# A change to a kernel

A Trainium2 kernel in raw Bass. Each change is traced through the code before it is run; then its result is given, and at the end why.

## The inputs

From the reference program:

~~~python
kernel_name = 'mk_adaln_attn_ffn_d1_seqx_r8_3b5f33'
~~~

The reference program's inputs, by name, type and shape:

~~~text
x: float32 [32, 128, 128]
cond_512: float32 [32, 64]
L0_cond_weight: float32 [128, 128]
L0_cond_bias: float32 [128]
L0_cond_affine_w: float32 [128, 64]
L0_cond_affine_b: float32 [128]
L0_attn_Wq: float32 [128, 1024]
L0_attn_Wk: float32 [128, 256]
L0_attn_Wv: float32 [128, 256]
L0_attn_Wpost: float32 [1024, 128]
L0_cond2_k_aff_w: float32 [128, 64]
L0_cond2_k_aff_b: float32 [128]
L0_cond2_k_w: float32 [128, 128]
L0_cond2_k_b: float32 [128]
L0_cond2_o_aff_w: float32 [128, 64]
L0_cond2_o_aff_b: float32 [128]
L0_cond2_o_w: float32 [128, 128]
L0_cond2_o_b: float32 [128]
L0_ffn_gate_w: float32 [8, 128]
L0_ffn_W1: float32 [8, 128, 128]
L0_ffn_b1: float32 [8, 128]
L0_ffn_W2: float32 [8, 128, 128]
L0_ffn_b2: float32 [8, 128]
~~~

## The kernel

This version passes the check below. Parts that the changes do not touch are left out, as marked.

~~~python
from contextlib import ExitStack
import numpy as np
import concourse.bass as bass
from concourse import mybir
F32 = mybir.dt.float32
BF16 = mybir.dt.bfloat16
I32 = mybir.dt.int32
ALU = mybir.AluOpType
ACT = mybir.ActivationFunctionType
AX = mybir.AxisListType
P = 128
BATCH = 32
TOKENS = BATCH * P
COND = 64
GROUPS, HPG, KEY = 4, 4, 64
HEADS = GROUPS * HPG
CHUNKS = HEADS * KEY // P
MH, MD = 16, 8
SHIFTS = MH // 2 + 1
EXPERTS = 8
CAP = int(1.25 * TOKENS / EXPERTS)
QUAD = 4
QUADS = BATCH // QUAD
CLAMP = 256.0
EPS = 1e-8
KEY_SCALE = 1.0 / KEY ** 0.5
MIX_SCALE = 1.0 / MD ** 0.5
EARLY, RECENT = range(BATCH - QUAD), range(BATCH - QUAD, BATCH)
LOOP_FROM, LOOP_TO = 4, BATCH - 2
def build(nc, xT, condT, aff_wT, aff_b, mod_wT, mod_b, wq, wk, wv, wpost, gate_wT,
          w1, b1T, w2, b2, out):
    ctx = ExitStack()
    with ctx:
        def sb(name, shape, dt=F32):
            return ctx.enter_context(nc.sbuf_tensor(name, shape, dt))
        def pb(name, shape, dt=F32):
            return ctx.enter_context(nc.psum_tensor(name, shape, dt))
        def sem(name):
            return ctx.enter_context(nc.semaphore(name))
        x_all = sb("x_all", [P, TOKENS])
        tok_all = sb("tok_all", [P, TOKENS])
        acc_all = sb("acc_all", [P, BATCH, P])
        logits = sb("logits", [P, BATCH, EXPERTS])
        ident = sb("ident", [P, P])
# ... lines 45 to 55 left out
        gate_sb = sb("gate_sb", [P, EXPERTS])
# ... lines 57 to 76 left out
        row_max = sb("row_max", [P, P])
# ... lines 78 to 121 left out
        bank_s = pb("bank_s", [P, HPG, P])
        bank_t = [pb(f"bank_t{i}", [P, HPG, P]) for i in range(2)]
        bank_a = [pb(f"bank_a{i}", [P, 512]) for i in range(2)]
        misc = [pb(f"misc{i}", [P, QUAD, P]) for i in range(3)]
# ... lines 126 to 128 left out
        def att_bank(g):
            return bank_a[g % 2][:, 0:HPG * (KEY + 1)].rearrange("p (w e) -> p w e", e=KEY + 1)
# ... lines 131 to 134 left out
        s_const, s_blank, s_zero = sem("const"), sem("blank"), sem("zero")
# ... lines 136 to 140 left out
        s_s_mm, s_max, s_t_mm, s_prob = sem("s_mm"), sem("max"), sem("t_mm"), sem("prob")
        s_av_mm, s_rden, s_att = sem("av_mm"), sem("rden"), sem("att")
        s_neg_mm, s_neg = sem("neg_mm"), sem("neg")
# ... lines 144 to 150 left out
        s_o_mm, s_tok, s_log_mm, s_log = (sem("o_mm"), sem("tok"),
                                                      sem("log_mm"), sem("log"))
# ... lines 153 to 157 left out
        ROUTE_STEPS = {}
        def n(b):
            return b + 1
        def need(eng, s, v):
            if not (isinstance(v, int) and v <= 0):
                eng.wait_ge(s, v)
        def has(b):
            return not isinstance(b, int) or 0 <= b < BATCH
        def bank_users(bank, s):
            a, c, h, d = s + 1, s - 1, s - 2, s - 3
            return ((("q0", a, [(s_q, 2 * a + 1)]), ("q1", a, [(s_q, 2 * a + 2)]),
                     ("kv", a, [(s_v, n(a)), (s_k, 4 * n(a))]), ("y", a + 1, [(s_y_raw, n(a + 1))])),
                    (("att0", c, [(s_attT, 2 * c + 1)]), ("neg", s, [(s_neg, n(s))]), ("kx", c, [(s_kxT, n(c))]),
                     ("kxn", c, [(s_kx2, n(c))]), ("o", d, [(s_tok, n(d))])),
                    (("att1", c, [(s_attT, 2 * c + 2)]), ("post", c, [(s_x1T, n(c))]), ("mix", d, [(s_mixT, n(d))])))[bank]
        def bank_free(eng, bank, s, use):
            now = bank_users(bank, s)
            at = [u[0] for u in now].index(use)
            for _, b, readers in (*reversed(now[:at]), *reversed(bank_users(bank, s - 1))):
                if has(b):
                    for sm, v in readers:
                        eng.wait_ge(sm, v)
                    return
        def slots(eng, slot):
            for s in range(-2, LOOP_FROM):
                slot(s, s % 2)
            with eng.Fori(LOOP_FROM // 2, LOOP_TO // 2) as two:
                slot(two * 2, 0)
                slot(two * 2 + 1, 1)
            for s in range(LOOP_TO, BATCH + 3):
                slot(s, s % 2)
        def s_is(s, number):
            return isinstance(s, int) and s == number
        def late(s):
            return isinstance(s, int) and s > BATCH
        def col(b):
            return bass.ds(b * P, P)
        block = ctx.enter_context(nc.Block())
        @block.vector
        def _(dve):
            V = nc.vector
# ... lines 199 to 201 left out
            V.memset(v1[:, :, :, :], 1.0).then_inc(s_zero, 1)
            V.memset(row_max[:, :], 0.0).then_inc(s_zero, 1)
            dve.wait_ge(s_ld_modw, 16)
            V.tensor_tensor(modw_sq[:, :, :], modw_sb[:, :, :], modw_sb[:, :, :], ALU.mult).then_inc(s_sq, 1)
# ... lines 206 to 220 left out
            dve.wait_ge(s_zero, 5)
            def group_max(s, g):
                dve.wait_ge(s_s_mm, 4 * s + g + 1)
                need(dve, s_neg_mm, n(s - 1))
                V.tensor_reduce(row_max[:, HPG * g:HPG * (g + 1)], bank_s[:, :, :], AX.X,
                                ALU.max).then_inc(s_max, 1)
            def invert(s, g):
                dve.wait_ge(s_av_mm, 4 * s + g + 1)
                need(dve, s_att, 4 * s + g - 1)
                V.reciprocal(recip_den[:, g % 2, :].unsqueeze(2), att_bank(g)[:, :, KEY:KEY + 1]).then_inc(s_rden, 1)
            def normalise(s, g):
                need(dve, s_attT_mm, 2 * n(s - 1))
                dve.wait_ge(s_rden, 4 * s + g + 1)
                V.tensor_tensor(att[:, HPG * g:HPG * (g + 1), :], att_bank(g)[:, :, 0:KEY],
                                recip_den[:, g % 2, :].unsqueeze(2).to_broadcast([P, HPG, KEY]),
                                ALU.mult).then_inc(s_att, 1)
            steps = [0]
            def step(ins):
                steps[0] += 1
                ins.then_inc(s_rt, 1)
                dve.wait_ge(s_rt, steps[0])
                return steps[0]
            def over_e(t):
                return t.unsqueeze(2).to_broadcast([P, t.shape[1], EXPERTS])
            def over_t(t, tiles=range(BATCH)):
                return t[:, :].unsqueeze(1).to_broadcast([P, len(tiles), EXPERTS])
            def part(t, tiles):
                return t[:, tiles[0]:tiles[-1] + 1]
            def first_choice(tiles):
                lg, rs, cd, fi = (part(t, tiles) for t in (logits, rest, cand, first))
                top, key_ = part(r_max, tiles), part(r_key, tiles)
                step(V.tensor_reduce(top, lg, AX.X, ALU.max))
                ROUTE_STEPS["exp", tiles[0]] = step(V.tensor_tensor(rs, lg, over_e(top), ALU.subtract))
                step(V.scalar_tensor_tensor(out=cd, in0=rs, scalar=0.0, in1=over_t(rank8, tiles),
                                            op0=ALU.is_equal, op1=ALU.mult))
                step(V.tensor_reduce(key_, cd, AX.X, ALU.max))
                step(V.tensor_tensor(fi, over_t(rank8, tiles), over_e(key_), ALU.is_equal))
            def second_choice(tiles, exps):
                rs, cd, fi, ch, gt = (part(t, tiles) for t in (rest, cand, first, chosen, gates))
                top, key_ = part(r_max, tiles), part(r_key, tiles)
                dve.wait_ge(s_rt_exp, exps)
                step(V.scalar_tensor_tensor(out=rs, in0=fi, scalar=-2.0, in1=gt, op0=ALU.mult, op1=ALU.add))
                step(V.tensor_reduce(top, rs, AX.X, ALU.max))
                step(V.tensor_tensor(cd, rs, over_e(top), ALU.is_equal))
                step(V.tensor_tensor(cd, cd, over_t(rank8, tiles), ALU.mult))
                step(V.tensor_reduce(key_, cd, AX.X, ALU.max))
                step(V.tensor_tensor(ch, over_t(rank8, tiles), over_e(key_), ALU.is_equal))
                step(V.tensor_tensor(ch, ch, fi, ALU.add))
            def slot(s, j):
                a, c, h, d = s + 1, s - 1, s - 2, s - 3
                A, B, C, H, D = has(a), has(s), has(c), has(h), has(d)
                ja, jc, jh, jd = 1 - j, 1 - j, j, 1 - j
                if B:
                    group_max(s, 3)
                if A:
                    dve.wait_ge(s_yT, n(a))
                    V.tensor_tensor(x_all[:, col(a)], x_all[:, col(a)], yT[:, :], ALU.add).then_inc(s_xy, 1)
                if D:
                    dve.wait_ge(s_weight, n(d))
                    need(dve, s_mix, n(d - 1))
                    V.tensor_tensor(mix_lo[:, :, :].rearrange("p r (h e) -> p r h e", e=MD),
                                    weight[:, jd, 0:MH // 2, :].unsqueeze(3).to_broadcast([P, MH // 2, MH, MD]),
                                    bass.AP(kx2, jd * 2 * P, [[4 * P, P], [MD, MH // 2], [MD, MH], [1, MD]]),
                                    ALU.mult).then_inc(s_lo, 1)
                if D:
                    V.tensor_reduce(h_den[:, :], weight[:, jd, :, :].rearrange("p r h -> p h r"), AX.X,
                                    ALU.add).then_inc(s_hden, 1)
                    dve.wait_ge(s_lo, 4 * d + 1)
                    V.tensor_tensor(mix_lo[:, 0:4, :], mix_lo[:, 0:4, :], mix_lo[:, 4:8, :], ALU.add).then_inc(s_lo, 1)
                if C:
                    dve.wait_ge(s_post_mm, n(c))
                    dve.wait_ge(s_xy, n(c))
                    V.tensor_tensor(x_all[:, col(c)], misc[2][:, 0, :], x_all[:, col(c)], ALU.add).then_inc(s_x1T, 1)
                if D:
                    dve.wait_ge(s_hden, n(d))
                    V.reciprocal(h_rden[:, :], h_den[:, :]).then_inc(s_hrden, 1)
                    dve.wait_ge(s_lo, 4 * d + 2)
# ... lines 298 to 300 left out
                def mixed():
                    if D:
                        dve.wait_ge(s_lo, 4 * d + 4)
                        dve.wait_ge(s_hi, 4 * d + 4)
                        V.tensor_tensor(mix_sum[:, :], mix_lo[:, 0, :], mix_hi[:, 0, :], ALU.add).then_inc(s_msum, 1)
                        dve.wait_ge(s_hrden, n(d))
                        dve.wait_ge(s_msum, n(d))
                        need(dve, s_mixT_mm, n(d - 1))
                        V.tensor_tensor(mix[:, :].rearrange("p (h e) -> p h e", e=MD),
                                        mix_sum[:, :].rearrange("p (h e) -> p h e", e=MD),
                                        h_rden[:, :].unsqueeze(2).to_broadcast([P, MH, MD]), ALU.mult).then_inc(s_mix, 1)
                def head_scores():
                    if H:
                        dve.wait_ge(s_pair, n(h))
                        need(dve, s_shifted, n(h - 1))
                        V.tensor_reduce(score[:, 0:SHIFTS, 0:MH], pair[:, :, :].rearrange("p r (h e) -> p r h e", e=MD),
                                        AX.X, ALU.add).then_inc(s_score, 1)
                    if H:
                        dve.wait_ge(s_score, n(h))
                        V.tensor_copy(score[:, 1:MH // 2, MH:2 * MH], score[:, 1:MH // 2, 0:MH]).then_inc(s_twice, 1)
                    if H:
                        dve.wait_ge(s_twice, n(h))
                        top = MH // 2 - 1
                        V.tensor_copy(score[:, SHIFTS:MH, 0:MH],
                                      bass.AP(score, top * (2 * MH - 1) + MH,
                                              [[2 * MH * MH, P], [-(2 * MH - 1), top], [1, MH]])).then_inc(s_mirror, 1)
                    if H:
                        dve.wait_ge(s_mirror, n(h))
                        V.tensor_reduce(h_max[:, :], score[:, :, 0:MH].rearrange("p r h -> p h r"), AX.X,
                                        ALU.max).then_inc(s_hmax, 1)
                    if H:
                        dve.wait_ge(s_hmax, n(h))
                        need(dve, s_weight, n(h - 1))
                        V.tensor_tensor(shifted[:, :, :], score[:, :, 0:MH],
                                        h_max[:, :].unsqueeze(1).to_broadcast([P, MH, MH]),
                                        ALU.subtract).then_inc(s_shifted, 1)
                if late(s):
                    head_scores()
                    mixed()
                    if s == BATCH + 1:
                        dve.wait_ge(s_log, 1)
                        dve.wait_ge(s_const, 3)
                        first_choice(EARLY)
                    else:
                        second_choice(EARLY, 1)
                else:
                    mixed()
                    head_scores()
                if A:
                    dve.wait_ge(s_k, 4 * n(a))
                    need(dve, s_s_mm, 4 * n(a - 2))
                    V.tensor_copy(k16[:, ja, :, :, :], k_pad[:, ja, :, :, :]).then_inc(s_k16, 1)
                if B:
                    invert(s, 0)
                if B:
                    normalise(s, 0)
                if B:
                    invert(s, 1)
                if A:
                    group_max(a, 0)
                if B:
                    normalise(s, 1)
                if A:
                    group_max(a, 1)
                if B:
                    invert(s, 2)
                if A:
                    group_max(a, 2)
                if B:
                    normalise(s, 2)
                if has(a + 1):
                    dve.wait_ge(s_y_raw, n(a + 1))
                    need(dve, s_kv_mm, n(a))
                    need(dve, s_xy, n(a))
                    V.tensor_scalar(yT[:, :], y_raw[:, :], CLAMP, -CLAMP, ALU.min, ALU.max).then_inc(s_yT, 1)
                if B:
                    invert(s, 3)
                if B:
                    normalise(s, 3)
            slots(dve, slot)
            dve.wait_ge(s_log, 2)
            first_choice(RECENT)
            second_choice(RECENT, 2)
            ROUTE_STEPS["count"] = step(V.tensor_reduce(count[:, :], chosen[:, :, :].rearrange("p t e -> p e t"),
                                                        AX.X, ALU.add))
            step(V.tensor_reduce(r_key[:, :], gates[:, :, :], AX.X, ALU.add))
            step(V.reciprocal(r_max[:, :], r_key[:, :]))
            step(V.tensor_tensor(gates[:, :, :], gates[:, :, :], over_e(r_max[:, :]), ALU.mult))
            step(V.tensor_tensor(gates[:, :, :], gates[:, :, :], chosen[:, :, :], ALU.mult))
            dve.wait_ge(s_cnt_mm, 1)
            step(V.tensor_scalar(keep[:, :], misc[0][:, 0, 0:EXPERTS], float(CAP), None, ALU.is_le))
# ... lines 392 to 407 left out
            runs = dve.value_load(n_run[0:1, 0:1], min_val=2, max_val=EXPERTS - 1)
            dve.wait_ge(s_x1n, QUADS)
            for q in range(QUADS):
                dve.wait_ge(s_b2_mm, q + 1)
                t = acc_all[:, q * QUAD:(q + 1) * QUAD, :]
                V.tensor_tensor(t, t, bank_b[q % len(bank_b)], ALU.add).then_inc(s_b2, 1)
            dve.wait_ge(s_b2, QUADS)
            with dve.Fori(0, runs) as k:
                with dve.Fori(0, QUADS // 2) as two:
                    q = two * 2
                    for i in range(2):
                        dve.wait_ge(s_gate_now, k + 1)
                        dve.wait_ge(s_e_mm, k * QUADS + q + i + 1)
                        for t in range(QUAD):
                            tile = (q + i) * QUAD + t
# ... lines 423 to 427 left out
        def _(sp):
# ... lines 429 to 439 left out
            sp.dma_start(wpost_sb[:, :, :], wpost.rearrange("(c k) n -> k c n", k=P)).then_inc(s_ld_post, 16)
            sp.dma_start(gate_sb[:, :], gate_wT).then_inc(s_ld_post, 16)
            sp.dma_start(w1_sb[:, :, :], w1.rearrange("e h f -> h e f")).then_inc(s_ld_ffn, 16)
            sp.dma_start(w2_sb[:, :, :], w2.rearrange("e h f -> h e f")).then_inc(s_ld_ffn, 16)
# ... lines 444 to 448 left out
            before_last = sp.value_load(n_run[0:1, 1:2], min_val=1, max_val=EXPERTS - 1)
            for q in range(QUADS):
                sp.wait_ge(s_e, before_last * (QUADS * QUAD) + (q + 3) * QUAD)
                sp.dma_start(out[q * QUAD * P:(q + 1) * QUAD * P, :].rearrange("(t p) c -> p t c", p=P),
                             acc_all[:, q * QUAD:(q + 1) * QUAD, :]).then_inc(s_out, 16)
            sp.wait_ge(s_out, 16 * QUADS)
        @block.tensor
        def _(pe):
            mm = nc.tensor.matmul
            pe.wait_ge(s_ld_mod, 64)
            for m in range(3):
                last = mm(misc[0][:, 0, m * BATCH:(m + 1) * BATCH], affw_sb[:, m, :], cond_sb[:, :],
                          start=(m == 0), stop=True, skip_group_check=True)
            last.then_inc(s_style_mm, 1)
            pe.wait_ge(s_sq, 2)
            for m in range(3):
                last = mm(misc[1][:, 0, m * BATCH:(m + 1) * BATCH], modw_sq[:, m, :], style_sq[:, m, :],
                          start=(m == 0), stop=True, skip_group_check=True)
            last.then_inc(s_power_mm, 1)
            pe.wait_ge(s_power, 1)
            pe.wait_ge(s_const, 2)
            pe.wait_ge(s_ld_qkv, 48)
            def scores(s, j, g):
                need(pe, s_max, 4 * s + g)
                for i in range(2):
                    last = mm(bank_s[:, 2 * i:2 * i + 2, :], q16[:, j, 2 * g + i, :],
                              k16[:, j, g, :, :], start=(i == 0), stop=True, skip_group_check=True)
                last.then_inc(s_s_mm, 1)
            def scores_t(s, j, g):
                need(pe, s_prob, 4 * s + g - 1)
                for par in range(2):
                    mm(bank_t[g % 2][:, par:HPG:2, :], k_pad[:, j, g, par, :],
                       qT[:, j, 2 * g:2 * g + 2, :], start=(par == 0), stop=False, skip_group_check=True)
                for w in range(HPG):
                    last = mm(bank_t[g % 2][:, w, :], pick[:, HPG * g + w, :], neg_max[:, :],
                              start=False, stop=True, skip_group_check=True)
                last.then_inc(s_t_mm, 1)
            def attend(s, j, g):
                pe.wait_ge(s_prob, 4 * s + g + 1)
                need(pe, s_att, 4 * s + g - 1)
                for w in range(HPG):
                    last = mm(att_bank(g)[:, w, :], prob[:, g % 2, w, :], v1[:, j, g, :],
                              start=(w == 0), stop=True, skip_group_check=True)
                last.then_inc(s_av_mm, 1)
            def queries(b, half):
                for c in range(4 * half, 4 * half + 4):
                    last = mm(misc[0][:, c % 4, :], wq_sb[:, c * P:(c + 1) * P], yT[:, :],
                              start=(c % 4 == 0), stop=True, skip_group_check=True)
                last.then_inc(s_q_mm, 1)
            def att_transpose(b, half):
                pe.wait_ge(s_att, 4 * b + 2 * half + 2)
                for c in range(4 * half, 4 * half + 4):
                    last = nc.tensor.transpose(misc[1 + half][:, c % 4, :],
                                               att[:, 2 * c:2 * c + 2, :].rearrange("p h e -> p (h e)"),
                                               ident[:, :])
                last.then_inc(s_attT_mm, 1)
            half_early = len(EARLY) // 2
            def gate_logits(tiles):
                pe.wait_ge(s_tok, tiles[-1] + 1)
                for b in tiles:
                    last = mm(bank_s[:, :, :].rearrange("p w f -> p (w f)")[:, b * EXPERTS:(b + 1) * EXPERTS],
                              tok_all[:, col(b)], gate_sb[:, :], start=(b == 0), stop=True, skip_group_check=True)
                last.then_inc(s_log_mm, 1)
            def x1_transpose(quads):
                pe.wait_ge(s_x1T, BATCH)
                for q in quads:
                    need(pe, s_x1n, q - 3)
                    for t in range(QUAD):
                        last = nc.tensor.transpose(bank_x[q % 4][:, t, :], x_all[:, col(q * QUAD + t)], ident[:, :])
                    last.then_inc(s_x1n_mm, 1)
            def slot(s, j):
                a, c, h, d = s + 1, s - 1, s - 2, s - 3
                A, B, C, H, D = has(a), has(s), has(c), has(h), has(d)
                ja = 1 - j
                if s_is(s, BATCH + 1):
                    x1_transpose(range(QUADS // 2, QUADS))
                if C:
                    bank_free(pe, 1, s, "att0")
                    att_transpose(c, 0)
                if B:
                    scores(s, j, 3)
                if C:
                    bank_free(pe, 2, s, "att1")
                    att_transpose(c, 1)
                if A:
                    pe.wait_ge(s_yT, n(a))
                    queries(a, 0)
                if B:
                    bank_free(pe, 1, s, "neg")
                    pe.wait_ge(s_max, 4 * s + 4)
                    nc.tensor.transpose(misc[1][:, 0, :], row_max[:, :], ident[:, :]).then_inc(s_neg_mm, 1)
                if C:
                    if isinstance(s, int) and c == 0:
                        pe.wait_ge(s_ld_post, 32)
                    pe.wait_ge(s_attT, 2 * n(c))
                    for k in range(CHUNKS):
                        last = mm(misc[2][:, 0, :], wpost_sb[:, k, :], attT[:, k, :],
                                  start=(k == 0), stop=(k == CHUNKS - 1))
                    last.then_inc(s_post_mm, 1)
                if s_is(s, BATCH):
                    gate_logits(EARLY[half_early:])
                if B:
                    pe.wait_ge(s_neg, n(s))
                    scores_t(s, j, 0)
                if A:
                    bank_free(pe, 0, s, "q1")
                    queries(a, 1)
                if C:
                    bank_free(pe, 1, s, "kx")
                    pe.wait_ge(s_x1s, n(c))
                    mm(misc[1][:, 0, :], modw_sb[:, 1, :], x1s[:, :], start=True, stop=True).then_inc(s_kx_mm, 1)
                if B:
                    scores_t(s, j, 1)
                if C:
                    pe.wait_ge(s_kxT, n(c))
                    nc.tensor.transpose(misc[1][:, 0, :], kxT[:, :], ident[:, :]).then_inc(s_kxn_mm, 1)
                if D:
                    bank_free(pe, 2, s, "mix")
                    pe.wait_ge(s_mix, n(d))
                    nc.tensor.transpose(misc[2][:, 0, :], mix[:, :], ident[:, :]).then_inc(s_mixT_mm, 1)
                if A:
                    bank_free(pe, 0, s, "kv")
                    for i in range(2):
                        mm(misc[0][:, i, :], wk_sb[:, i * P:(i + 1) * P], yT[:, :],
                           start=(i == 0), stop=True, skip_group_check=True)
                    mm(misc[0][:, 2:4, :].rearrange("p a f -> p (a f)"), yT[:, :], wv_sb[:, :], start=False,
                       stop=True, skip_group_check=True).then_inc(s_kv_mm, 1)
                if B:
                    attend(s, j, 0)
                if D:
                    bank_free(pe, 1, s, "o")
                    pe.wait_ge(s_mixT, n(d))
                    mm(misc[1][:, 0, :], modw_sb[:, 2, :], mixT[:, :], start=True, stop=True).then_inc(s_o_mm, 1)
                if B:
                    scores_t(s, j, 2)
                if B:
                    attend(s, j, 1)
                if A:
                    pe.wait_ge(s_q16, n(a))
                    pe.wait_ge(s_k16, n(a))
                    scores(a, ja, 0)
                if B:
                    scores_t(s, j, 3)
                if s_is(s, BATCH - 1):
                    pe.wait_ge(s_max, 4 * BATCH)
                    gate_logits(EARLY[:half_early])
                if A:
                    scores(a, ja, 1)
                if B:
                    attend(s, j, 2)
                if A:
                    scores(a, ja, 2)
                if has(a + 1):
                    bank_free(pe, 0, s, "y")
                    pe.wait_ge(s_xs, n(a + 1))
                    mm(misc[0][:, 0, :], modw_sb[:, 0, :], xs[:, j, :], start=True, stop=True).then_inc(s_y_mm, 1)
                if B:
                    attend(s, j, 3)
                if s_is(s, BATCH):
                    x1_transpose(range(QUADS // 2))
                if s_is(s, BATCH + 2):
                    gate_logits(RECENT)
            slots(pe, slot)
            pe.wait_ge(s_log, 2)
            pe.wait_ge(s_rt, ROUTE_STEPS["count"])
            mm(misc[0][:, 0, 0:EXPERTS], ones[:, :], count[:, :], start=True, stop=True).then_inc(s_cnt_mm, 1)
            pe.wait_ge(s_rt, ROUTE_STEPS["gates"])
            for i in range(2):
                src = gates[:, i * 16:(i + 1) * 16, :].rearrange("p t e -> p (t e)")
                last = nc.tensor.transpose(misc[1][:, i, :], src, ident[:, :])
            last.then_inc(s_gT_mm, 1)
            pe.wait_ge(s_gT, 1)
            pe.wait_ge(s_x1n, QUADS)
            pe.wait_ge(s_ld_ffn, 16 * (3 + P // EXPERTS))
            for q in range(QUADS):
                need(pe, s_b2, q - len(bank_b) + 1)
                i = q * QUAD
                mm(bank_b[q % len(bank_b)], gatesT[:, i // 16, :],
                   b2_rows[:, i % 16:i % 16 + QUAD, :],
                   start=True, stop=True).then_inc(s_b2_mm, 1)
            def hidden(q, i):
                mm(bank_t[i][:, :, :], w1_now[:, :], tok_all[:, bass.ds(q * QUAD * P, QUAD * P)],
                   start=True, stop=True).then_inc(s_h_mm, 1)
            def output(k, q, i):
                pe.wait_ge(s_w2_now, k + 1)
                pe.wait_ge(s_h, k * QUADS + q + 1)
                pe.wait_ge(s_e, (k * QUADS + q + 1) * QUAD)
                for t in range(QUAD):
                    last = mm(bank_e[i][:, t, :], hT[:, i, t * P:(t + 1) * P],
                              w2_run[:, bass.ds(k, 1), :].rearrange("p a f -> p (a f)"),
                              start=(t == 0), stop=True, skip_group_check=True)
                last.then_inc(s_e_mm, 1)
            pe.wait_ge(s_tok, BATCH)
            pe.wait_ge(s_rt, ROUTE_STEPS["n"])
# ... lines 643 to 646 left out
            with pe.Fori(0, runs) as k:
                with pe.Fori(0, QUADS // 2 - 1) as two:
                    for i in range(2):
                        output(k, two * 2 + i, i)
                        hidden(two * 2 + (2 + i), i)
                for i in range(2):
                    output(k, QUADS - 2 + i, i)
                pe.wait_ge(s_w1, k + 2)
                for i in range(2):
                    hidden(i, i)
        @block.scalar
        def _(act):
            def f(out_, in_, func=ACT.Copy, **kw):
                return nc.scalar.activation(out_, in_, func, **kw)
# ... lines 661 to 670 left out
            def exp_scores(s, g):
                act.wait_ge(s_t_mm, 4 * s + g + 1)
                need(act, s_av_mm, 4 * s + g - 1)
                f(prob[:, g % 2, :, :], bank_t[g % 2][:, :, :], ACT.Exp, scale=KEY_SCALE).then_inc(s_prob, 1)
            def copy_q(b, j, half):
                act.wait_ge(s_q_mm, 2 * b + half + 1)
                need(act, s_t_mm, 4 * n(b - 2))
                need(act, s_q16, n(b - 2))
                f(qT[:, j, 4 * half:4 * half + 4, :], misc[0][:, :, :]).then_inc(s_q, 1)
            def copy_att(b, half):
                need(act, s_post_mm, n(b - 1))
                act.wait_ge(s_attT_mm, 2 * b + half + 1)
                f(attT[:, 4 * half:4 * half + 4, :], misc[1 + half][:, :, :]).then_inc(s_attT, 1)
            def route_exp(tiles):
                act.wait_ge(s_rt, ROUTE_STEPS["exp", tiles[0]])
                f(gates[:, tiles[0]:tiles[-1] + 1, :], rest[:, tiles[0]:tiles[-1] + 1, :], ACT.Exp).then_inc(s_rt_exp, 1)
            def copy_logits(tiles, products):
                act.wait_ge(s_log_mm, products)
                cols = slice(tiles[0] * EXPERTS, (tiles[-1] + 1) * EXPERTS)
                f(logits[:, tiles[0]:tiles[-1] + 1, :].rearrange("p t e -> p (t e)"),
                  bank_s[:, :, :].rearrange("p w f -> p (w f)")[:, cols]).then_inc(s_log, 1)
            def copy_x1(quads):
                for q in quads:
                    act.wait_ge(s_x1n_mm, q + 1)
                    f(acc_all[:, q * QUAD:(q + 1) * QUAD, :], bank_x[q % 4]).then_inc(s_x1n, 1)
            def slot(s, j):
                a, c, h, d = s + 1, s - 1, s - 2, s - 3
                A, B, C, H, D = has(a), has(s), has(c), has(h), has(d)
                ja, jc, jh, jd = 1 - j, 1 - j, j, 1 - j
                def head_weights():
                    if H:
                        act.wait_ge(s_shifted, n(h))
                        need(act, s_mix, n(h - 2))
                        need(act, s_hi, 4 * n(h - 2))
                        f(weight[:, jh, :, :], shifted[:, :, :], ACT.Exp, scale=MIX_SCALE).then_inc(s_weight, 1)
                if s_is(s, BATCH + 2):
                    route_exp(EARLY)
                if late(s):
                    head_weights()
                if s_is(s, BATCH + 1):
                    copy_x1(range(QUADS // 2, QUADS))
                if C:
                    copy_att(c, 0)
                    copy_att(c, 1)
                if A:
                    copy_q(a, ja, 0)
                if B:
                    act.wait_ge(s_neg_mm, n(s))
                    need(act, s_t_mm, 4 * n(s - 1))
                    f(neg_max[:, :], misc[1][:, 0, :], scale=-1.0).then_inc(s_neg, 1)
                if C:
                    act.wait_ge(s_x1T, n(c))
                    need(act, s_kx_mm, n(c - 1))
                    act.wait_ge(s_demod, 5)
                    f(x1s[:, :], x_all[:, col(c)], scale=style[:, 1, bass.ds(c, 1)]).then_inc(s_x1s, 1)
                if B:
                    exp_scores(s, 0)
                if A:
                    copy_q(a, ja, 1)
                if C:
                    act.wait_ge(s_kx_mm, n(c))
                    need(act, s_kxn_mm, n(c - 1))
                    act.wait_ge(s_demod, 5)
                    f(kxT[:, :], misc[1][:, 0, :], ACT.Identity, scale=demod[:, 1, bass.ds(c, 1)],
                      bias=modb_sb[:, 1:2]).then_inc(s_kxT, 1)
                if B:
                    exp_scores(s, 1)
                if C:
                    act.wait_ge(s_kxn_mm, n(c))
                    need(act, s_lo, 4 * n(c - 2))
                    need(act, s_hi, 4 * n(c - 2))
# ... lines 742 to 748 left out
                if A:
# ... lines 750 to 752 left out
                    for src in range(2):
                        for par in range(2):
                            f(k_pad[par * KEY:(par + 1) * KEY, ja, src:GROUPS:2, par, :],
                              misc[0][src * KEY:(src + 1) * KEY, 0:2, :]).then_inc(s_k, 1)
                if A:
                    act.wait_ge(s_q, 2 * n(a))
                    need(act, s_s_mm, 4 * n(a - 2))
                    f(q16[:, ja, :, :], qT[:, ja, :, :]).then_inc(s_q16, 1)
                if not late(s):
                    head_weights()
                if A:
                    need(act, s_av_mm, 4 * n(a - 2))
                    f(v1[:, ja, :, 0:KEY],
                      misc[0][:, 2:4, :].rearrange("p a (g e) -> p (a g) e", e=KEY)).then_inc(s_v, 1)
                if B:
                    exp_scores(s, 2)
                if D:
                    act.wait_ge(s_o_mm, n(d))
                    act.wait_ge(s_demod, 5)
                    f(tok_all[:, col(d)], misc[1][:, 0, :], ACT.Identity, scale=demod[:, 2, bass.ds(d, 1)],
                      bias=modb_sb[:, 2:3]).then_inc(s_tok, 1)
                if B:
                    exp_scores(s, 3)
                if has(a + 1):
                    act.wait_ge(s_y_mm, n(a + 1))
                    need(act, s_yT, n(a))
                    act.wait_ge(s_demod, 5)
                    f(y_raw[:, :], misc[0][:, 0, :], ACT.Identity, scale=demod[:, 0, bass.ds(a + 1, 1)],
                      bias=modb_sb[:, 0:1]).then_inc(s_y_raw, 1)
                if s_is(s, BATCH):
                    copy_logits(EARLY, 2)
                    copy_x1(range(QUADS // 2))
                if s_is(s, BATCH + 2):
                    copy_logits(RECENT, 3)
            slots(act, slot)
            route_exp(RECENT)
            act.wait_ge(s_gT_mm, 1)
            f(gatesT[:, :, :], misc[1][:, 0:2, :]).then_inc(s_gT, 1)
            def set_expert(k, e):
                f(gate_run[:, bass.ds(k, 1), :].rearrange("p a t -> p (a t)"),
                  gates[:, :, bass.ds(e, 1)].rearrange("p t a -> p (t a)")).then_inc(s_gate_now, 1)
                f(w2_run[:, bass.ds(k, 1), :], w2_sb[:, bass.ds(e, 1), :]).then_inc(s_w2_now, 1)
            def set_hidden(e):
                f(b1_now[:, :], b1_sb[:, bass.ds(e, 1)]).then_inc(s_b1, 1)
                f(w1_now[:, :], w1_sb[:, bass.ds(e, 1), :].rearrange("p a f -> p (a f)")).then_inc(s_w1, 1)
            def relu(count, i):
                act.wait_ge(s_h_mm, count)
                f(hT[:, i, :], bank_t[i][:, :, :].rearrange("p t f -> p (t f)"), ACT.Relu,
                  bias=b1_now[:, :]).then_inc(s_h, 1)
# ... lines 802 to 810 left out
            with act.Fori(0, runs) as k:
                e = act.value_load(order[0:1, bass.ds(k + 1, 1)], min_val=0, max_val=EXPERTS - 1)
                set_expert(k + 1, e)
                with act.Fori(0, QUADS // 2 - 1) as two:
                    for i in range(2):
                        relu(k * QUADS + two * 2 + (3 + i), i)
                act.wait_ge(s_h, k * QUADS + QUADS)
                act.wait_ge(s_demod, 5)
                set_hidden(e)
                act.wait_ge(s_b1, k + 2)
                for i in range(2):
                    relu(k * QUADS + (QUADS + 1 + i), i)
        @block.gpsimd
        def _(pool):
            G = nc.gpsimd
            G.memset(ident[:, :], 0.0).then_inc(s_blank, 1)
            G.memset(pick[:, :, :], 0.0).then_inc(s_blank, 1)
            pool.wait_ge(s_blank, 2)
            G.affine_select(out=ident[:, :], in_=ident[:, :], compare_op=ALU.not_equal, fill=1.0, base=0,
                            pattern=[[-1, P]], channel_multiplier=1).then_inc(s_const, 1)
            G.affine_select(out=pick[:, :, :], in_=pick[:, :, :], compare_op=ALU.not_equal, fill=1.0, base=0,
                            pattern=[[-1, HEADS], [0, P]], channel_multiplier=1).then_inc(s_const, 1)
            pool.wait_ge(s_style, 3)
            def slot(s, j):
                a, c, h, d = s + 1, s - 1, s - 2, s - 3
                A, B, C, H, D = has(a), has(s), has(c), has(h), has(d)
                ja, jc, jh, jd = 1 - j, 1 - j, j, 1 - j
                def xs_of(b, jb):
                    need(pool, s_y_mm, n(b - 2))
                    pool.wait_ge(s_style, 3)
                    G.tensor_tensor(xs[:, jb, :], x_all[:, col(b)],
                                    style[:, 0, bass.ds(b, 1)].to_broadcast([P, P]), ALU.mult).then_inc(s_xs, 1)
                if D:
# ... lines 844 to 867 left out
                if isinstance(s, int) and s == 0:
                    for e in range(EXPERTS):
                        G.memset(index8[:, e:e + 1], float(e))
                        last = G.memset(rank8[:, e:e + 1], float(EXPERTS - e))
                    last.then_inc(s_const, 1)
            slots(pool, slot)
_INS = ("xT", "condT", "aff_wT", "aff_b", "mod_wT", "mod_b", "wq", "wk", "wv", "wpost", "gate_wT",
        "w1", "b1T", "w2", "b2")
def kernel(x, cond_512, L0_cond_weight, L0_cond_bias, L0_cond_affine_w, L0_cond_affine_b, L0_attn_Wq,
# ... lines 877 to 894 left out
    ins = [nc.dram_tensor(f"in_{k}", arrays[k].shape, mybir.dt.from_np(arrays[k].dtype),
                          kind="ExternalInput").ap() for k in _INS]
    out = nc.dram_tensor("out", (TOKENS, P), F32, kind="ExternalOutput").ap()
# ... lines 898 to 901 left out
~~~

## The check

Each version is built for the chip and then run in the instruction-level simulator with its race detector on. The run must end, and the outputs must be finite and agree with the reference within bounds. A version can fail by a data race, a semaphore race, a deadlock, NaN or inf, wrong values, a read of memory that it has not written, or a refusal by the build. The simulator fills memory that was never written with NaN and refuses most reads of bytes that still belong to an earlier tile. The race detector takes semaphore waits and drains, with what follows from them, as order. Queue order serves between TensorE's matmuls and transposes, except in the row-tile case below; on another engine it does not order a compute instruction's write after an earlier compute instruction's read, whatever the distance. It also counts as data races, when nothing orders them, two engines on one PSUM bank and 32-partition quadrant, reads included; two matmuls from different row tiles of one tiling mode into one bank and quadrant; and two Pool instructions in which different Q7 cores both read or both write the same 16 partitions, the cores being counted from each operand's start partition. A wait on an engine's compute instruction covers its earlier compute instructions. Most reads of SBUF or PSUM bytes last written under another tensor's name are refused, padding included.

## Change 1, to the kernel above

~~~diff
--- before.py
+++ after.py
@@ -334,14 +334,14 @@
                         V.tensor_tensor(shifted[:, :, :], score[:, :, 0:MH],
                                         h_max[:, :].unsqueeze(1).to_broadcast([P, MH, MH]),
                                         ALU.subtract).then_inc(s_shifted, 1)
+                if s_is(s, BATCH + 2):
+                    dve.wait_ge(s_log, 1)
+                    dve.wait_ge(s_const, 3)
+                    first_choice(EARLY)
                 if late(s):
                     head_scores()
                     mixed()
-                    if s == BATCH + 1:
-                        dve.wait_ge(s_log, 1)
-                        dve.wait_ge(s_const, 3)
-                        first_choice(EARLY)
-                    else:
+                    if s == BATCH + 2:
                         second_choice(EARLY, 1)
                 else:
                     mixed()
@@ -364,19 +364,19 @@
                     group_max(a, 1)
                 if B:
                     invert(s, 2)
+                if B:
+                    normalise(s, 2)
+                if B:
+                    invert(s, 3)
                 if A:
                     group_max(a, 2)
                 if B:
-                    normalise(s, 2)
+                    normalise(s, 3)
                 if has(a + 1):
                     dve.wait_ge(s_y_raw, n(a + 1))
                     need(dve, s_kv_mm, n(a))
                     need(dve, s_xy, n(a))
                     V.tensor_scalar(yT[:, :], y_raw[:, :], CLAMP, -CLAMP, ALU.min, ALU.max).then_inc(s_yT, 1)
-                if B:
-                    invert(s, 3)
-                if B:
-                    normalise(s, 3)
             slots(dve, slot)
             dve.wait_ge(s_log, 2)
             first_choice(RECENT)
@@ -521,7 +521,9 @@
                 A, B, C, H, D = has(a), has(s), has(c), has(h), has(d)
                 ja = 1 - j
                 if s_is(s, BATCH + 1):
-                    x1_transpose(range(QUADS // 2, QUADS))
+                    gate_logits(EARLY[half_early:])
+                if s_is(s, BATCH + 2):
+                    gate_logits(RECENT[:-1])
                 if C:
                     bank_free(pe, 1, s, "att0")
                     att_transpose(c, 0)
@@ -545,8 +547,6 @@
                         last = mm(misc[2][:, 0, :], wpost_sb[:, k, :], attT[:, k, :],
                                   start=(k == 0), stop=(k == CHUNKS - 1))
                     last.then_inc(s_post_mm, 1)
-                if s_is(s, BATCH):
-                    gate_logits(EARLY[half_early:])
                 if B:
                     pe.wait_ge(s_neg, n(s))
                     scores_t(s, j, 0)
@@ -589,29 +589,29 @@
                     scores(a, ja, 0)
                 if B:
                     scores_t(s, j, 3)
-                if s_is(s, BATCH - 1):
-                    pe.wait_ge(s_max, 4 * BATCH)
-                    gate_logits(EARLY[:half_early])
                 if A:
                     scores(a, ja, 1)
                 if B:
                     attend(s, j, 2)
+                if B:
+                    attend(s, j, 3)
                 if A:
                     scores(a, ja, 2)
                 if has(a + 1):
                     bank_free(pe, 0, s, "y")
                     pe.wait_ge(s_xs, n(a + 1))
                     mm(misc[0][:, 0, :], modw_sb[:, 0, :], xs[:, j, :], start=True, stop=True).then_inc(s_y_mm, 1)
-                if B:
-                    attend(s, j, 3)
                 if s_is(s, BATCH):
+                    pe.wait_ge(s_max, 4 * BATCH)
+                    gate_logits(EARLY[:half_early])
+                if s_is(s, BATCH + 2):
+                    gate_logits(RECENT[-1:])
                     x1_transpose(range(QUADS // 2))
-                if s_is(s, BATCH + 2):
-                    gate_logits(RECENT)
             slots(pe, slot)
             pe.wait_ge(s_log, 2)
             pe.wait_ge(s_rt, ROUTE_STEPS["count"])
             mm(misc[0][:, 0, 0:EXPERTS], ones[:, :], count[:, :], start=True, stop=True).then_inc(s_cnt_mm, 1)
+            x1_transpose(range(QUADS // 2, QUADS))
             pe.wait_ge(s_rt, ROUTE_STEPS["gates"])
             for i in range(2):
                 src = gates[:, i * 16:(i + 1) * 16, :].rearrange("p t e -> p (t e)")
@@ -704,11 +704,10 @@
                         need(act, s_hi, 4 * n(h - 2))
                         f(weight[:, jh, :, :], shifted[:, :, :], ACT.Exp, scale=MIX_SCALE).then_inc(s_weight, 1)
                 if s_is(s, BATCH + 2):
+                    copy_logits(EARLY, 2)
                     route_exp(EARLY)
                 if late(s):
                     head_weights()
-                if s_is(s, BATCH + 1):
-                    copy_x1(range(QUADS // 2, QUADS))
                 if C:
                     copy_att(c, 0)
                     copy_att(c, 1)
@@ -779,13 +778,11 @@
                     act.wait_ge(s_demod, 5)
                     f(y_raw[:, :], misc[0][:, 0, :], ACT.Identity, scale=demod[:, 0, bass.ds(a + 1, 1)],
                       bias=modb_sb[:, 0:1]).then_inc(s_y_raw, 1)
-                if s_is(s, BATCH):
-                    copy_logits(EARLY, 2)
-                    copy_x1(range(QUADS // 2))
                 if s_is(s, BATCH + 2):
-                    copy_logits(RECENT, 3)
+                    copy_logits(RECENT, 4)
             slots(act, slot)
             route_exp(RECENT)
+            copy_x1(range(QUADS))
             act.wait_ge(s_gT_mm, 1)
             f(gatesT[:, :, :], misc[1][:, 0:2, :]).then_inc(s_gT, 1)
             def set_expert(k, e):
~~~

### Trace

1. The diff, hunk by hunk.
- DVE, late slots: `first_choice(EARLY)` with `dve.wait_ge(s_log, 1)` moves from slot 33 to the head of slot 34. It touches logits, rest, cand, first and s_rt.
- DVE, tail of the slot: new order invert 2, normalise 2, invert 3, `group_max(a, 2)`, normalise 3, yT. It touches recip_den, bank_a, bank_s, s_rden, s_att and s_max.
- PE, slot heads: `x1_transpose(4..7)` leaves slot 33. `gate_logits(EARLY[half_early:])` enters slot 33 and `gate_logits(RECENT[:-1])` enters slot 34. They touch bank_s and s_log_mm.
- PE, mid slot 32: the old second gate product is removed.
- PE, tail: `gate_logits(EARLY[:half_early])` moves from slot 31 to the end of slot 32, attend 3 goes before `scores(a, ja, 2)`, and the end of slot 34 gets `gate_logits(RECENT[-1:])` and `x1_transpose(0..3)`.
- PE, after the slots: `x1_transpose(4..7)` follows the count product.
- ACT: `copy_logits(EARLY, 2)` moves from the end of slot 32 to the head of slot 34. `copy_logits(RECENT, ...)` now waits for 4. Both copy_x1 calls become `copy_x1(range(QUADS))` after `route_exp(RECENT)`.

2. DVE tail against PE tail, middle trip s=10, a=11. Can the new order cycle?
- PE issues scores(11,1), which needs s_max 45 from group_max(11,0).
- attend(10,2) needs s_prob 43 and s_att 41. attend(10,3) needs s_prob 44 and s_att 42, which is normalise(10,1).
- scores(11,2) needs s_max 46, from group_max(11,1).
- DVE issues normalise 1, group_max(11,1), invert 2 (s_av_mm 43), normalise 2, invert 3 (s_av_mm 44), then group_max(11,2), which waits s_s_mm 47.
- PE raises s_av_mm to 44 before scores(11,2), so invert 3 does not wait on anything behind it. exp_scores(10,3) on ACT needs s_t_mm 44 and s_av_mm 42, both earlier on PE. No cycle appears in the printed lines.

3. Does invert 3 overwrite recip_den half 1 too early? It has `need(dve, s_att, 4 * s + g - 1)`, that is 42, so normalise(10,1) has completed. attend(10,3) writes bank_a[1] after the same value. In the next slot attend(11,1) needs s_att 44. `scores(a, ja, 2)` overwrites bank_s only after s_max 46. At s=-1 there is no B, so group_max(0,0..2) runs without an invert or normalise; for s=31 there is no A, so attend 3 and invert 3 stand alone. This part closes.

4. Gate products. EARLY is 0..27 and half_early is 14. All products lie in bank_s, columns 8b to 8b+7; bank_s is `[P, HPG, P]` in F32, 512 words, one whole bank.
- Product 1: end of slot 32, `pe.wait_ge(s_max, 4 * BATCH)` = 128 closes the last DVE read of bank_s. s_tok ≥ 14 holds already.
- Product 2: head of slot 33, tiles 14..27, s_tok ≥ 28. Slot 32 wrote token 29, so s_tok reaches 30 before this needs anything new.
- Product 3: head of slot 34, tiles 28, 29, 30, s_tok ≥ 31. ACT's slot 33 has d=30 and gives 31.
- Product 4: end of slot 34, tile 31, s_tok ≥ 32, from d=31 in slot 34.
The s_log_mm values are therefore 1, 2, 3, 4, and `copy_logits(RECENT, 4)` matches. Only b=0 has start=True, so the later tiles find clear bits in their own columns and overwrite, as the Trainium skill's PSUM page describes.

5. Who keeps PE off bank_s while ACT reads it? The first read is `copy_logits(EARLY, 2)` at the head of ACT's slot 34. Its only wait is `act.wait_ge(s_log_mm, products)` with 2; it reads columns 0..223 on all partitions and raises s_log to 1.
Product 3 writes columns 224..247 of the same bank on all partitions. Its only wait in gate_logits is `pe.wait_ge(s_tok, tiles[-1] + 1)`, that is 31. ACT raises s_tok to 31 in slot 33, before it issues the copy, so this wait says nothing about the copy.
In the old order the copy stood in slot 32 and the next gate product waited for s_tok 32, raised by ACT after the copy; that wait covered the read. The new third product lost that cover.

6. Does another wait order the pair, either way?
- Copy before product 3: PE would need s_log, or an ACT increment after the copy, directly or through other waits. The slot 33 head on PE has product 2. Its remaining PE work (D, d=30) waits `s_mix` 31 and `s_mixT` 31, and bank_free for "mix" and "o" asks for earlier s_mixT and s_tok values. None is raised by ACT after its slot 34 head, or by DVE after its wait for `s_log`. `pe.wait_ge(s_log, 2)` comes only after the slots.
- Product 3 before the copy: ACT would need s_log_mm 3 or a later PE increment, directly or through other waits. ACT's slot 33 waits reach `s_o_mm` 31, raised by PE in slot 33, before product 3.
So the pair is unordered in both directions. The disjoint columns do not help: the PSUM page makes a TensorE write and a ScalarE read of one bank and quadrant a collision whatever the columns. On timing, both become ready about when token 30 is done, so real overlap is likely too.

7. Does a hang come before it? DVE slot 34 waits s_log 1, which ACT gives at its slot 34 head from s_log_mm 2. `route_exp(EARLY)` then waits for a step of first_choice, which needs nothing more from ACT. head_weights has h=32 and is absent. mixed() at d=31 uses weight from ACT's slot 33. PE's slot 34 waits s_mix 32, then leads to s_tok 32 and product 4. s_const 3 is raised by Pool in slot 0. No cycle.

8. x1 path. PE transposes quads 0..3 at the end of slot 34 with no s_x1n need, then quads 4..7 need s_x1n 1..4. ACT reaches copy_x1 after route_exp(RECENT), which needs s_log 2 and DVE steps only. The count product comes before the second transposes and waits on DVE and ACT progress that does not depend on s_x1n. It finishes. The definition of bank_x is left out, so its aliasing is not judged.

9. Weighing. The attention reorder, the counts and the x1 order close on their waits. The third gate product against `copy_logits(EARLY, 2)` in bank_s has no ordering wait on any schedule, so the race detector should report a PSUM bank conflict between PE and ACT. Values would probably have matched had the copy landed undisturbed, so the forecast is a data race and nothing earlier.

Verdict before the run: it fails with a data race (chance of passing: 4 in 100).

### Result

The version failed with a data race.

~~~text
PsumBankConflict: PSUM bank conflict (core 0): PE WRITE(bank_s) and the earlier Activation READ(bank_s) both use PSUM bank 0, partitions 0-31, and nothing orders them: the earlier instruction is Activation instruction #707 and engine PE is only synchronized with Activation instructions through #706.
Prior Instruction I-3071 : ACT Activation wait:S[log_mm]>=2 out=[dt.float32@logits_set:[[256, 128], [1, 224]]] in=[dt.float32@bank_s_set:[[512, 128], [1, 224]], 0, 1, 0] func=ActivationFunctionType.Copy  update:S[log]++1
Current Instruction I-2215 :  PE Matmult wait:S[tok]>=31 out=[dt.float32@bank_s_set+224:[[512, 128], [1, 8]]] in=[dt.float32@gate_sb_set:[[8, 128], [1, 8]], dt.float32@tok_all_set+3584:[[4096, 128], [1, 128]]] start_tensor_calc=False stop_tensor_calc=True tile_size=(128, 128) tile_position=(0, 0) 
~~~

## Trying a fix

Step 5 found this and step 6 confirmed it: Activation I-3071 is `copy_logits(EARLY, 2)`, with log_mm 2 and columns 0..223; PE I-2215 is product 3's first matmul, with tok 31 and offset 224. PE must wait for s_log 1 first.

~~~diff
--- before.py
+++ after.py
@@ -524,4 +524,5 @@
                     gate_logits(EARLY[half_early:])
                 if s_is(s, BATCH + 2):
+                    pe.wait_ge(s_log, 1)
                     gate_logits(RECENT[:-1])
                 if C:
~~~

The new wait puts product 3 and product 4 behind the early copy. ACT reaches that copy from PE's slot 33 work and s_log_mm 2, so no cycle forms. The second s_log increment follows product 4 and hence this wait. The remaining risk is a second fault behind the first, in the moved x1 copies or in left-out aliases such as bank_x; it looks small. Chance of passing: 88 in 100.

The patched version passed the check.

The run confirms that `pe.wait_ge(s_log, 1)` closes the fault and leaves no second one that the check finds; the patched version was not run on a chip. It is a cure: the copy and product 3 use one bank, and the wait orders them. It also holds the PE work queued behind product 3 until the early copy is done. Letting `copy_logits(EARLY, 2)` wait for 3 products would order the pair the other way. No moved hunk was tested alone.

## Why change 1 failed

In the passing kernel the copy stood in slot 32 and `gate_logits(RECENT)` waited for s_tok 32, an increment ACT makes after the copy. Moving the copy and splitting off a product that needs less removed that cover.

The deciding rule is bank and quadrant, not columns, from the stated check and the Trainium skill's PSUM page. That page measures such overlap as status 1004 and mostly wrong data for the reader.

The trace in hindsight. Steps 5 and 6 decided it, and they hold: they name the pair and the missing order both ways. The product counts of step 4 hold too. Step 8 rested on left-out lines for bank_x and left its aliasing unjudged. The patched version keeps the invert 3 order, the x1 moves and the late `copy_x1(range(QUADS))`, and passed with them together. Step 6's overlap in time is likely, not shown by a run. Step 1 is wrong on one place: `first_choice(EARLY)` does not stand at the head of DVE's slot 34 but after that slot's `if D:` work on `mix_lo`, `h_den` and `h_rden`; it also writes `r_max` and `r_key`, which the step leaves out. Neither slip touches the cause.

To carry over. When a PSUM read is moved later or a group of matmuls into its bank is split, recompute which increment the next write waits for and whether that increment comes after the read, directly or through other waits. If it does not, order the write after the read by a further wait, as the patch does, or the read after the write; disjoint columns of one bank and quadrant do not excuse a missing wait.
